# A change to a kernel

A Trainium2 kernel in raw Bass. Each change is traced through the code before it is run; then its result is given, and at the end why.

## The kernel

This version passes the check below. Parts that the changes do not touch are left out, as marked.

~~~python
import concourse.bass as bass
from concourse import mybir
from contextlib import ExitStack
F32 = mybir.dt.float32
F32R = mybir.dt.float32r
BF16 = mybir.dt.bfloat16
I32 = mybir.dt.int32
ACT = mybir.ActivationFunctionType
ALU = mybir.AluOpType
AX = mybir.AxisListType
P = 128
B, S, D = 8, 256, 256
# ... lines 13 to 15 left out
W = 512
NW = T // W
# ... lines 18 to 27 left out
Q_COL, K_COL = 0, KC * P
CONV_Q, CONV_K = 2 * KC * P, 2 * KC * P + CK * P
WV_COL = CONV_K + CK * P
WO_COL = WV_COL + VC * D
HEAD_COLS = WO_COL + VC * D
PIECES = 4
PIECE = HEAD_COLS // PIECES
PAIRS = HK // 2
STEPS = 2 * NW
AFT_EPS, AFT_FLOOR = 1.1920929e-07, 1e-6
NH, HD = 32, 8
HPG = 32 // HD
NG = NH // HPG
RING2 = 4
FAR = 1e30
GK, GC = 16, 32
NGC = S // GC
GLA_EPS = 1e-5
TRI = S + P
class Layer:
    def __init__(self, J, comb, R, E, act, gated, scale, router):
        self.J, self.comb, self.R, self.E = J, comb, R, E
        self.act, self.gated, self.scale, self.router = act, gated, scale, router
        self.ncomb = comb[1] - comb[0]
        self.cols = (2 if gated else 1) * KC * P + D
        self.softmax = 16 if E == 16 else 8
class Stage:
    def __init__(self, kind, name, before):
        self.kind, self.name = kind, name
        self.f = FFNS[name] if kind == 'ffn' else None
        (self.pieces, self.steps, self.prods, self.ln, self.lnp, self.tr, self.route, self.l0, self.soft, self.xd) = before
FFNS = {
    'L0': Layer(J=L0_E + 1, comb=(1, L0_E + 1), R=L0_E, E=8, act=ACT.Silu, gated=True, scale=0.5, router=0),
    'L1': Layer(J=14, comb=(3, 14), R=L1_E, E=8, act=ACT.Silu, gated=True, scale=0.5, router=1),
    'AFT': Layer(J=L1_DFF // P, comb=(0, 0), R=0, E=0, act=ACT.Silu, gated=True, scale=1.0, router=None),
    'L2': Layer(J=L2_E + L2_SH, comb=(L2_SH, L2_SH + L2_E), R=L2_E, E=16, act=ACT.Gelu, gated=False, scale=0.5, router=2),
    'L3': Layer(J=17, comb=(0, 17), R=L3_E + 1, E=10, act=ACT.Silu, gated=True, scale=0.5, router=3),
}
MAXW = max(_f.J * _f.cols for _f in FFNS.values())
# ... lines 67 to 80 stand in the diff
def build(nc, d, out):
    with ExitStack() as ctx:
        def size_of(shape, dt):
            n = 2 if dt == BF16 else 4
            for s in shape[1:]:
                n *= s
            return -(-n // 64) * 64
        class Region:
            def __init__(self, lo, hi):
                self.hi, self.at = hi, lo
            def put(self, name, shape, dt=F32):
                t = nc.alloc_sbuf_tensor_at(name, shape, dt, offset=self.at)
                self.at += size_of(shape, dt)
                assert self.at <= self.hi, (name, self.at - self.hi)
                return t
        main = Region(-(-nc.sbuf_base // 64) * 64, nc.sbuf_usable_end)
        X = main.put('X', [P, NT, D])
        XTH = main.put('XTH', [P, KC, T], F32R)
        XTL = main.put('XTL', [P, KC, T], F32R)
        RAW = main.put('RAW', [P, RAW_SLOTS, RAW_COLS])
        IDZ = main.put('IDZ', [P, S])
        TAB = main.put('TAB', [P, 2, P])
        ID, BLK, ONE = TAB[:, 0, :], TAB[0:112, 1, 0:112], TAB[0:112, 1, 112:113]
        IDB = main.put('IDB', [P, P], BF16)
        CSH = main.put('CSH', [112, len(SHIFTS)], I32)
        RWR = main.put('RWR', [P, 4, KC, 16])
        RWH = main.put('RWH', [P, 4, KC, 16], F32R)
        RWL = main.put('RWL', [P, 4, KC, 16], F32R)
        EB = main.put('EB', [P, 8])
        ORD = main.put('ORD', [P, 16])
        PARTS = main.put('PARTS', [112, 2])
        ST6 = main.put('ST6', [P, NT, 6])
        MV = main.put('MV', [P, NT, 2])
        VE = main.put('VE', [P, 2 * NT])
        SD = main.put('SD', [P, 2 * NT])
        RS = main.put('RS', [P, 2 * NT])
        xn0 = main.at
        XN = main.put('XN', [P, NT, D])
        a0, a1 = main.at, nc.sbuf_usable_end
# ... lines 120 to 123 left out
        SEL = r.put('SEL', [112, 17 * P], BF16)
        HH = r.put('HH', [P, 2, W], F32R)
        HL = r.put('HL', [P, 2, W], F32R)
        LGF = r.put('LGF', [16, W])
# ... lines 128 to 135 left out
        GS = r.put('GS', [P, 2, W])
        HT = r.put('HT', [P, 2, W])
        HF = r.put('HF', [P, 2, W])
# ... lines 139 to 154 left out
        QS = r.put('QS', [P, W])
        KS = r.put('KS', [P, W])
# ... lines 157 to 167 left out
        QG = r.put('QG', [P, W])
        QH = r.put('QH', [P, W], F32R)
        QL = r.put('QL', [P, W], F32R)
        KH = r.put('KH', [P, W], F32R)
        KL = r.put('KL', [P, W], F32R)
        v0 = r.at
        VH = r.put('VH', [P, 2, W // P, D], F32R)
        VL = r.put('VL', [P, 2, W // P, D], F32R)
# ... lines 176 to 243 left out
        bank = [ctx.enter_context(nc.psum_tensor(f'bank{i}', [P, W], F32)) for i in range(8)]
# ... lines 245 to 256 left out
        xn_ready, turned, xt_hi, xt_lo = sem('xn_ready'), sem('turned'), sem('xt_hi'), sem('xt_lo')
        logits, lg_sb, lg_turned, lg_kept = sem('logits'), sem('lg_sb'), sem('lg_turned'), sem('lg_kept')
# ... lines 259 to 265 left out
        up_done, act_done, prod_done, h_done = sem('up_done'), sem('act_done'), sem('prod_done'), sem('h_done')
# ... lines 267 to 293 left out
        pieces = steps = prods = ln = lnp = tr = route = l0 = soft = xd = 0
        for s in STAGES:
            kind, _, name = s.partition(':')
            st = Stage(kind, name, (pieces, steps, prods, ln, lnp, tr, route, l0, soft, xd))
            if kind == 'ffn':
                pieces += st.f.J
                steps += NW * st.f.J
                prods += NW * st.f.ncomb * st.f.gated
                route += st.f.router is not None
                l0 += name == 'L0'
                soft += name in ('L1', 'L2', 'L3')
                xd += NW
            if name != 'AFT':
                ln += 1
                lnp += 2 if name in AHEAD_LAYERS else 1
                tr += 1
# ... lines 310 to 312 left out
            if kind == 'attn1':
                pieces += KC
                tr += 1
# ... lines 316 to 336 left out
        def xt(k, lo, n):
            return XTH[:, k, bass.ds(lo, n)], XTL[:, k, bass.ds(lo, n)]
        RING = (6, 7, 4, 5)
        HALF = NT // 2
# ... lines 341 to 344 left out
        def ln_moments(tiles):
# ... lines 346 to 348 left out
            part = slice(tiles[0], tiles[-1] + 1)
            nc.vector.tensor_scalar(VE[:, part], MV[:, part, 1], LN_EPS, None, ALU.add).then_inc(ln_var, 1)
        def ln_deviations(dve, tiles, before):
            dve.wait_ge(ln_sd, before + 1)
            part = slice(tiles[0], tiles[-1] + 1)
            step(nc.vector.reciprocal(RS[:, part], SD[:, part]))
        def ln_norm(tiles, dst):
            for t in tiles:
                nc.vector.tensor_scalar(dst(t), X[:, t, :], MV[:, t, 0:1], RS[:, t:t + 1],
                                        ALU.subtract, ALU.mult).then_inc(xn_ready, 1)
# ... lines 359 to 364 left out
        def ln_scalar(act, tiles, before):
            act.wait_ge(ln_var, before + 1)
            part = slice(tiles[0], tiles[-1] + 1)
            nc.scalar.activation(SD[:, part], VE[:, part], ACT.Sqrt).then_inc(ln_sd, 1)
        def turn_pair(o, src, p, slots):
            for k in range(KC):
                for q in range(2):
                    last = nc.tensor.transpose(o[:, (2 * k + q) * P:(2 * k + q + 1) * P],
                                               src[:, (2 * p + q) % slots, k * P:(k + 1) * P], ID)
# ... lines 374 to 378 left out
        def pair_low(dve, o, n, p):
            dve.wait_ge(xt_hi, n * HALF + p + 1)
            part = slice(p * 2 * P, (p + 1) * 2 * P)
            nc.vector.tensor_tensor(XTL[:, :, part], o[:, :].rearrange('p (k t) -> p k t', k=KC), f32(XTH[:, :, part]),
                                    ALU.subtract).then_inc(xt_lo, 1)
        def turn_tensor(pe, n, src, ready, before):
            for p in range(HALF):
                pe.wait_ge(ready, before + 2 * p + 2)
                if p >= len(RING):
                    pe.wait_ge(xt_lo, n * HALF + p - len(RING) + 1)
                turn_pair(bank[RING[p % len(RING)]], src, p, NT)
# ... lines 390 to 395 left out
        def logits_tensor(st, o, s):
            ff = st.f
            for k in range(KC):
                last = mm3(o[0:ff.E, :], (RWH[:, ff.router, k, 0:ff.E], RWL[:, ff.router, k, 0:ff.E]), xt(k, s * W, W),
                           k == 0, k == KC - 1)
            last.then_inc(logits, 1)
        def logits_kept(act, st, o, s):
            act.wait_ge(logits, 4 * st.route + s + 1)
            if st.route or s:
                act.wait_ge(lg_turned, 4 * st.route + s)
            nc.scalar.activation(LGF[0:st.f.E, :], o[0:st.f.E, :], ACT.Copy).then_inc(lg_sb, 1)
        def logits_turned(pe, st, o, s):
            E = st.f.E
            pe.wait_ge(lg_sb, 4 * st.route + s + 1)
# ... lines 410 to 412 left out
        def best_two(lo, hi, E):
# ... lines 414 to 418 left out
            for src, dst in ((le, rk), (cb, cb)):
                step(nc.vector.tensor_reduce(most, src, AX.X, ALU.max))
                step(nc.vector.tensor_tensor(dst, src, wide, ALU.is_ge))
                step(nc.vector.tensor_tensor(dst, dst, order, ALU.mult))
                step(nc.vector.tensor_reduce(most, dst, AX.X, ALU.max))
                step(nc.vector.tensor_tensor(dst, dst, wide, ALU.is_equal))
                if dst is rk:
                    step(nc.vector.scalar_tensor_tensor(cb, rk, -4.0, le, ALU.mult, ALU.add))
            step(nc.vector.tensor_tensor(rk, rk, cb, ALU.add))
        def soft_vector(dve, st, part):
            lo, hi = TILES[part]
            E = st.f.softmax
            dve.wait_ge(lg_kept, 4 * st.soft + (1, 4)[part])
# ... lines 432 to 434 left out
        def soft_scalar(act, st, part):
            lo, hi = TILES[part]
            E = st.f.softmax
            act.wait_ge(soft_in, 2 * st.soft + part + 1)
# ... lines 439 to 441 left out
        def best_vector(dve, st, part):
            lo, hi = TILES[part]
            E = st.f.softmax
            dve.wait_ge(soft_out, 2 * st.soft + part + 1)
# ... lines 446 to 448 left out
            step(nc.vector.tensor_tensor(le, le, SM[:, 1, lo:hi].unsqueeze(2).to_broadcast([P, hi - lo, E]), ALU.mult))
            best_two(lo, hi, E)
        def weigh_vector(dve, st, part):
            lo, hi = TILES[part]
            E, R = st.f.softmax, st.f.R
            cb = CB[:, lo:hi, 0:R]
            step(nc.vector.tensor_tensor(CB[:, lo:hi, 0:E], RK[:, lo:hi, 0:E], LE[:, lo:hi, 0:E], ALU.mult))
            for n in range(2):
                c = C3[:, lo:hi, n * R:(n + 1) * R]
                step(nc.vector.tensor_copy(c, cb))
                step(nc.vector.tensor_tensor(cb, cb, c, ALU.subtract))
            nc.vector.tensor_copy(C3[:, lo:hi, 2 * R:3 * R], cb).then_inc(comb_ready, 1)
        def comb_tensor(pe, st, n):
            lo, hi = COMB_TILES[n]
            rows = 3 * st.f.R
            pe.wait_ge(comb_ready, 2 * st.soft + min(n, 1) + 1)
            if n == 2:
                pe.wait_ge(comb_t, 3 * st.soft + 2)
            o = bank[5][:, :].bitcast(BF16)
            for t in range(lo, hi):
                last = nc.tensor.transpose(o[0:rows, (t - lo) * P:(t - lo + 1) * P], C3[:, t, 0:rows], IDB[:, :])
            last.then_inc(comb_turned, 1)
        def comb_scalar(act, st, n):
            lo, hi = COMB_TILES[n]
            rows = 3 * st.f.R
            act.wait_ge(comb_turned, 3 * st.soft + n + 1)
            nc.scalar.activation(CT3[0:rows, lo * P:hi * P], bank[5][:, :].bitcast(BF16)[0:rows, 0:(hi - lo) * P],
                                 ACT.Copy).then_inc(comb_t, 1)
        def route0_tensor(pe, st):
            pe.wait_ge(xt_lo, (st.tr + 1) * HALF)
# ... lines 479 to 501 left out
        def scores0_scalar(act, st):
            for half in range(2):
                act.wait_ge(sct_t, 2 * st.l0 + half + 1)
                for q in range(2):
                    last = nc.scalar.activation(SCT[:, (2 * half + q) * W:(2 * half + q + 1) * W],
                                                bank[4 + q][0:8, :], ACT.Copy)
                last.then_inc(sct_c, 1)
        def route0_vector(dve, st):
            dve.wait_ge(lg_turned, 4 * (st.route + 1))
            nc.vector.tensor_tensor(LG[:, :, 0:8], bank[4][:, 0:NT * 16].rearrange('p (t e) -> p t e', e=16)[:, :, 0:8],
                                    EB[:, :].unsqueeze(1).to_broadcast([P, NT, 8]), ALU.add).then_inc(l0_in, 1)
            dve.wait_ge(l0_out, st.l0 + 1)
            best_two(0, NT, L0_E)
            le, rk, cb = (t[:, :, 0:L0_E] for t in (LE, RK, CB))
            step(nc.vector.tensor_tensor(cb, le, rk, ALU.mult))
            step(nc.vector.tensor_scalar(rk, rk, 1.0, None, ALU.subtract))
            nc.vector.memset(CB[:, :, L0_E:8], -1.0)
            nc.vector.tensor_tensor(cb, cb, rk, ALU.add).then_inc(l0_score, 1)
        def search0_vector(dve, st, n):
            if n == 0:
                dve.wait_ge(score_in, 16 * L0_E * (st.l0 + 1))
                step(nc.vector.memset(LO[:, :], 0))
            step(nc.vector.tensor_tensor(CAND[:, :], LO[:, :], CSH[:, n:n + 1], ALU.bitwise_or))
            step(nc.vector.tensor_scalar(SG[:, :], SC[:, :], f32(CAND[:, :]), None, ALU.is_ge, ALU.add,
                                         accum_out=CNT[:, :]))
            nc.vector.tensor_scalar(FLG[:, :], CNT[:, :], float(L0_CAP), None, ALU.is_ge).then_inc(flags, 1)
            dve.wait_ge(nflags, len(SHIFTS) * st.l0 + n + 1)
            step(nc.vector.tensor_scalar(NF[:, :], bank[4][0:112, 0:1], 1.0, 1.0, ALU.max, ALU.subtract))
            step(nc.vector.tensor_scalar(INC[:, :], NF[:, :], float(1 << SHIFTS[n]), None, ALU.mult))
            step(nc.vector.tensor_tensor(LO[:, :], LO[:, :], INC[:, :], ALU.bitwise_or))
        def keep0_vector(dve, st):
            least = f32(LO[:, :])
            step(nc.vector.tensor_scalar(SG[:, :], SC[:, :], least, None, ALU.is_gt, ALU.add, accum_out=CNT[:, :]))
            step(nc.vector.tensor_scalar(CNT[:, :], CNT[:, :], -1.0, float(L0_CAP), ALU.mult, ALU.add))
            step(nc.vector.tensor_tensor(SG[:, :], SG[:, :], SC[:, :], ALU.mult))
            step(nc.vector.tensor_scalar(SC[:, :], SC[:, :], least, None, ALU.is_equal))
            step(nc.vector.tensor_tensor_scan(SQ[:, :], ONE.to_broadcast([112, T]), SC[:, :], 0.0, ALU.mult, ALU.add))
            step(nc.vector.scalar_tensor_tensor(SQ[:, :], SQ[:, :], CNT[:, :], SC[:, :], ALU.is_le, ALU.mult))
            step(nc.vector.scalar_tensor_tensor(SG[:, :], SQ[:, :], least, SG[:, :], ALU.mult, ALU.add))
            for n in range(2):
                step(nc.vector.tensor_copy(CT0[:, :], SG[:, :]))
                step(nc.vector.scalar_tensor_tensor(SG[:, :], CT0[:, :], PARTS[:, n:n + 1], SG[:, :], ALU.mult, ALU.add))
# ... lines 544 to 549 stand in the diff
            for m in range(2 if ff.gated else 1):
                for k in range(KC):
                    if before is not None and m == ff.gated and k == KC - 1:
                        pe.wait_ge(h_done, before + j)
                    col = j * ff.cols + (m * KC + k) * P
                    last = mm3(bank[2 * m + a][:, :], (WH[:, col:col + P], WL[:, col:col + P]), xt(k, tok, W), k == 0, k == KC - 1)
            return last
        def down_tensor(st, j, a, first, final):
            col = j * st.f.cols + st.f.cols - D
            for u in range(W // P):
                hid = slice(u * P, (u + 1) * P)
                last = mm3(bank[6 + u // 2][:, (u % 2) * D:(u % 2 + 1) * D],
                           (HH[:, a, hid], HL[:, a, hid]), (WH[:, col:col + D], WL[:, col:col + D]),
                           first and u % 2 == 0, final and u % 2 == 1)
            last.then_inc(down_done, 1)
        def round_tensor(pe, st, i, j0, steps, ahead):
            ff = st.f
            tok = at(nc.tensor, i, W, 0)
# ... lines 568 to 574 stand in the diff
                        pe.wait_ge(sel_in, 16 * (st.route + 1))
                        if st.name == 'L0':
                            pe.wait_ge(l0_comb, st.l0 + 1)
                        else:
# ... lines 579 to 585 stand in the diff
                    pe.wait_ge(h_ready, before + j)
                    down_tensor(st, j - 1, (j - 1) % 2, j - 1 == j0, False)
            pe.wait_ge(h_ready, before + ff.J)
            down_tensor(st, ff.J - 1, (ff.J - 1) % 2, ff.J - 1 == j0, True)
        def round_scalar(act, st, i, j0, steps, ahead):
            ff = st.f
            before = at(nc.scalar, i, ff.J - j0, steps - j0)
            for j in range(j0, ff.J):
# ... lines 594 to 604 stand in the diff
            prods = at(nc.vector, i, ff.ncomb, st.prods)
            for j in range(j0, ff.J):
                a = j % 2
                ahead(j, 0)
                weighted = ff.comb[0] <= j < ff.comb[1]
                dve.wait_ge(act_done, before + (j + 1))
                src = GS
                if ff.gated and weighted:
                    nc.vector.tensor_tensor(HT[:, a, :], GS[:, a, :], bank[2 + a][:, :], ALU.mult).then_inc(prod_done, 1)
# ... lines 614 to 629 stand in the diff
            for q in range(2):
                x = X[:, bass.ds(tile + 2 * q, 2), :]
                last = nc.vector.scalar_tensor_tensor(x, bank[6 + q][:, :].rearrange('p (t d) -> p t d', t=2),
                                                      st.f.scale, x, ALU.mult, ALU.add)
            return last
        def nothing(j, place):
            pass
        def rounds(eng, one_round, st, ahead):
            if st.name in AHEAD_LAYERS:
                one_round(eng, st, 0, 0, st.steps, ahead)
                with eng.Fori(1, NW) as i:
                    one_round(eng, st, i, 0, st.steps, nothing)
            elif st.name == 'L0':
                with eng.Fori(0, NW) as i:
                    one_round(eng, st, i, 1, st.steps + NW, nothing)
            else:
                with eng.Fori(0, NW) as i:
                    one_round(eng, st, i, 0, st.steps, nothing)
        def ffn_tensor(pe, st):
            tr, lead = st.tr * HALF, st.f.comb[0]
            def turn(p):
# ... lines 651 to 662 stand in the diff
                    comb_tensor(pe, st, 0)
                for what, n in AHEAD.get((j, place), ()):
# ... lines 665 to 675 stand in the diff
            if st.name == 'L0':
                turn_tensor(pe, st.tr, XN, xn_ready, st.ln * NT)
                route0_tensor(pe, st)
                def up(n):
                    up_tensor(pe, st, 0, n % 2, n * W).then_inc(up_done, 1)
                def down(n):
                    pe.wait_ge(h_ready, st.steps + n + 1)
                    if n:
                        pe.wait_ge(shared_done, NW * st.l0 + n)
                    down_tensor(st, 0, n % 2, True, True)
                pe.wait_ge(lg_sb, 4 * (st.route + 1))
                up(0)
                scores0_tensor(pe, st)
                up(1)
                for n in range(len(SHIFTS)):
                    if n < NW:
                        down(n)
                    count0_tensor(pe, st, n)
                    if n + 2 < NW:
                        up(n + 2)
            elif st.name == 'AFT':
                pe.wait_ge(xt_lo, tr)
            else:
                pe.wait_ge(consts, 3)
                for p in range(2):
                    turn(p)
                pe.wait_ge(xt_lo, tr + 2)
                logits_tensor(st, bank[5], 0)
                logits_turned(pe, st, bank[5][:, 0:64], 0)
                if not lead:
                    comb_tensor(pe, st, 0)
            rounds(pe, round_tensor, st, ahead)
        def ffn_scalar(act, st):
            lead = st.f.comb[0]
            def kept(s):
                act.wait_ge(lg_turned, 4 * st.route + s + 1)
                nc.scalar.activation(LG[:, 4 * s:4 * s + 4, 0:st.f.E], bank[5][:, 0:64].rearrange('p (t e) -> p t e', e=16)[:, :, 0:st.f.E],
                                     ACT.Copy).then_inc(lg_kept, 1)
            def ahead(j, place):
                if j == lead and lead and place == 0:
                    comb_scalar(act, st, 0)
                for what, n in AHEAD.get((j, place), ()):
                    if what == 'moments':
                        ln_scalar(act, range(*TILES[1]), st.lnp + 1)
                    if what == 'turn':
                        pair_high(act, bank[5], st.tr, n)
                    if what == 'logits':
                        logits_kept(act, st, bank[5], n)
                    if what == 'turn_logits':
                        kept(n)
                    if what == 'soft' and (n or lead):
                        soft_scalar(act, st, n)
                    if what == 'turn_comb':
                        comb_scalar(act, st, n)
            if st.name == 'L0':
                ln_scalar(act, range(NT), st.lnp)
                turn_scalar(act, st.tr)
                route0_scalar(act, st)
                for n in range(NW):
                    act.wait_ge(up_done, st.steps + n + 1)
                    nc.scalar.activation(GS[:, n % 2, :], bank[n % 2][:, :], ACT.Silu).then_inc(act_done, 1)
                    if n == 0:
                        scores0_scalar(act, st)
                    if n >= 2:
                        act.wait_ge(down_done, st.steps + n - 1)
                    act.wait_ge(h_done, st.steps + n + 1)
                    nc.scalar.activation(HH[:, n % 2, :], HF[:, n % 2, :], ACT.Copy).then_inc(hh_done, 1)
            elif st.name != 'AFT':
                ln_scalar(act, range(*TILES[0]), st.lnp)
                for p in range(2):
                    pair_high(act, bank[6 + p], st.tr, p)
                logits_kept(act, st, bank[5], 0)
                kept(0)
                if not lead:
                    soft_scalar(act, st, 0)
                    comb_scalar(act, st, 0)
            rounds(act, round_scalar, st, ahead)
        def ffn_vector(dve, st):
            lead = st.f.comb[0]
            def norm(s):
                if s > 1:
# ... lines 757 to 762 stand in the diff
                    if what == 'soft':
                        soft_vector(dve, st, n)
                    if what == 'best':
                        best_vector(dve, st, n)
                    if what == 'weigh':
                        weigh_vector(dve, st, n)
                    if what == 'moments':
                        ln_moments(range(*TILES[1]))
                    if what == 'norm':
                        if n == 1:
                            ln_deviations(dve, range(*TILES[1]), st.lnp + 1)
                        norm(n)
                    if what == 'turn':
                        pair_low(dve, bank[5], st.tr, n)
            if st.name == 'L0':
                ln_vector(dve, st)
                turn_vector(dve, st.tr)
                route0_vector(dve, st)
                def hidden(n):
                    dve.wait_ge(act_done, st.steps + n + 1)
                    nc.vector.tensor_tensor(HF[:, n % 2, :], GS[:, n % 2, :], bank[2 + n % 2][:, :], ALU.mult).then_inc(h_done, 1)
                    if n >= 2:
                        dve.wait_ge(down_done, st.steps + n - 1)
                    dve.wait_ge(hh_done, st.steps + n + 1)
                    nc.vector.tensor_tensor(HL[:, n % 2, :], HF[:, n % 2, :], f32(HH[:, n % 2, :]), ALU.subtract).then_inc(h_ready, 1)
                hidden(0)
                hidden(1)
                for n in range(len(SHIFTS)):
                    if n < NW:
                        dve.wait_ge(down_done, st.steps + n + 1)
                        add_result(st, n * (W // P)).then_inc(shared_done, 1)
                    search0_vector(dve, st, n)
                    if n + 2 < NW:
                        hidden(n + 2)
                keep0_vector(dve, st)
                dve.wait_ge(shared_done, NW * (st.l0 + 1))
            elif st.name != 'AFT':
                first, others = range(*TILES[0]), range(*TILES[1])
                ln_sums(first)
                ln_moments(first)
                ln_deviations(dve, first, st.lnp)
                norm(0)
                for p in range(2):
                    pair_low(dve, bank[6 + p], st.tr, p)
                ln_sums(others)
                if not lead:
                    soft_vector(dve, st, 0)
                    best_vector(dve, st, 0)
                    weigh_vector(dve, st, 0)
            rounds(dve, round_vector, st, ahead)
        def decay0_tensor(pe, st):
            pe.wait_ge(xt_lo, (st.tr + 1) * HALF)
            pe.wait_ge(a_split, 2)
            for n in range(NW):
                for k in range(KC):
                    last = mm3(bank[n][0:2 * HK, :], (WBGH[:, k, :], WBGL[:, k, :]), xt(k, n * W, W), k == 0, k == KC - 1)
# ... lines 819 to 822 left out
        def attn0_tensor(pe, st):
            decay0_tensor(pe, st)
            with pe.Fori(0, PAIRS) as i:
# ... lines 826 to 852 left out
                for s in range(STEPS):
# ... lines 854 to 863 left out
                    for q, col in enumerate((Q_COL, K_COL)):
                        for k in range(KC):
                            last = mm3(bank[q][:, :], weights(hh, col + k * P), xt(k, n * W, W), k == 0, k == KC - 1)
# ... lines 867 to 873 left out
                    for t in range(W // P):
                        for k in range(KC):
                            last = mm3(bank[4 + t // 2][:, (t % 2) * D:(t % 2 + 1) * D], xt(k, n * W + t * P, P),
# ... lines 877 to 888 left out
        def attn0_scalar(act, st):
            act.wait_ge(gates_t, 1)
            for n in range(NW):
                last = nc.scalar.activation(BG[:, n * W:(n + 1) * W], bank[n][0:2 * HK, :], ACT.Sigmoid, bias=BGB[:, :])
# ... lines 893 to 932 left out
        def attn0_vector(dve, st):
# ... lines 934 to 939 left out
            with dve.Fori(0, PAIRS) as i:
# ... lines 941 to 943 left out
                def weigh(s):
                    dve.wait_ge(dec_done, done + (s + 1))
                    dve.wait_ge(sc_done, done + (s + 1))
                    for b in range(2):
                        last = nc.vector.tensor_tensor(PF[:, b, :], bank[6 + b][:, 0:TRI], DEC[:, b, :], ALU.mult)
# ... lines 949 to 952 left out
                def add(s):
                    tile = (s % NW) * (W // P)
# ... lines 955 to 959 left out
                for s in range(STEPS):
# ... lines 961 to 972 left out
                    if s:
                        weigh(s - 1)
                        scores_lo(s - 1)
                    for b in range(2):
                        t0 = n * W + b * S
                        nc.vector.tensor_tensor_scan(DEC[:, b, 0:S], BB[:, hh, t0:t0 + S], IDZ[:, :], 0.0, ALU.mult, ALU.add)
                        last = nc.vector.tensor_tensor_scan(DEC[:, b, S:TRI], BB[:, hh, t0 + P:t0 + S], IDZ[:, 0:P], 0.0,
                                                            ALU.mult, ALU.add)
# ... lines 981 to 988 left out
                    nc.vector.tensor_tensor(QG[:, :], QS[:, :], GB[:, hh, n * W:(n + 1) * W], ALU.mult).then_inc(qg_done, 1)
                    if s:
                        add(s - 1)
                weigh(STEPS - 1)
                scores_lo(STEPS - 1)
                add(STEPS - 1)
        def attn0_pool(pool, st):
            def piece_lo(parity, slot, split):
                part = slice(slot * PIECE, (slot + 1) * PIECE)
                pool.wait_ge(w_hi, split)
                nc.gpsimd.tensor_tensor(HWL[:, parity, part], RAW[:, slot, 0:PIECE], f32(HWH[:, parity, part]),
# ... lines 1000 to 1007 left out
            with pool.Fori(0, PAIRS) as i:
                done = nc.gpsimd.snap(i * STEPS)
                for s in range(STEPS):
                    hh, n = divmod(s, NW)
                    for q, (src, hi, lo) in enumerate(((QG, QH, QL), (KS, KH, KL))):
                        pool.wait_ge(qk_hi, done * 2 + (2 * s + q + 1))
                        nc.gpsimd.tensor_tensor(lo[:, :], src[:, :], f32(hi[:, :]), ALU.subtract).then_inc(qk_ready, 1)
                    piece_lo(1 - hh, n, done + (st.pieces + PIECES * (hh + 1) + n + 1))
                    if n == 0:
                        nxt = nc.gpsimd.snap(i * 2 + (hh + 1))
                        nc.gpsimd.tensor_copy(HBIAS[:, 1 - hh, :].unsqueeze(1), CBIAS[:, bass.ds(nxt, 1), :]).then_inc(bias_in, 1)
        def attn0_sync(sp, st):
# ... lines 1020 to 1031 left out
            with sp.Fori(0, PAIRS) as i:
                for hh in range(2):
                    for q in range(PIECES):
                        sp.wait_ge(w_ready, i * (2 * PIECES) + (st.pieces + PIECES * (hh + 1) + q - RAW_SLOTS + 1))
                        sp.dma_start(RAW[:, q, 0:PIECE],
                                     d['wheads'][bass.ds(i * (2 * PIECES) + (PIECES * (hh + 1) + q), 1), :, :].rearrange('a p c -> p (a c)')
                                     ).then_inc(raw_in[q], 16)
                    sp.wait_ge(pv_done, i * STEPS + (NW * hh + NW))
                    sp.dma_start(BB[:, 1 - hh, :], dgates[bass.ds(i * 2 + (hh + 1), 1), :].to_broadcast([P, T])).then_inc(spread[1 - hh], 16)
                    sp.dma_start(GB[:, 1 - hh, :], dgates[bass.ds(i * 2 + (hh + HK + 1), 1), :].to_broadcast([P, T])).then_inc(spread[1 - hh], 16)
        def attn1_tensor(pe, st):
            turn_tensor(pe, st.tr, XN, rms_ready, 0)
            pe.wait_ge(w_ready, st.pieces + KC)
            pe.wait_ge(xt_lo, (st.tr + 1) * HALF)
# ... lines 1046 to 1067 left out
            turn_tensor(pe, st.tr + 1, XN, y_ready, 0)
        def attn1_scalar(act, st):
# ... lines 1070 to 1074 left out
            turn_scalar(act, st.tr)
# ... lines 1076 to 1099 left out
            turn_scalar(act, st.tr + 1)
        def attn1_vector(dve, st):
            dve.wait_ge(rms_sum, NT)
            nc.vector.tensor_scalar(VE[:, 0:NT], VE[:, 0:NT], 1.0 / D, AFT_EPS, ALU.mult, ALU.add).then_inc(rms_var, 1)
            dve.wait_ge(rms_sd, 1)
            step(nc.vector.reciprocal(RS[:, 0:NT], SD[:, 0:NT]))
            for t in range(NT):
                dve.wait_ge(x_plus, t + 1)
                nc.vector.tensor_scalar(XN[:, t, :], XN[:, t, :], RS[:, t:t + 1], None, ALU.mult).then_inc(rms_ready, 1)
            turn_vector(dve, st.tr)
# ... lines 1110 to 1115 left out
            nc.vector.tensor_scalar(VE[:, :], VE[:, :], 1.0 / D, AFT_EPS, ALU.mult, ALU.add).then_inc(qk_var, 1)
# ... lines 1117 to 1119 left out
            def weigh(t):
                dve.wait_ge(aft_w, t + 1)
                nc.vector.tensor_tensor(WF[:, t % 2, 0:D], WF[:, t % 2, D:2 * D], VS[:, t, :], ALU.mult).then_inc(aft_wv, 1)
            def divide(t):
# ... lines 1124 to 1126 left out
                step(nc.vector.tensor_tensor(NUM[:, :], DEN[:, :], bank[t % 4][:, 0:D], ALU.mult))
                nc.vector.tensor_tensor(XN[:, t, :], NUM[:, :], QKS[:, t, 0:D], ALU.mult).then_inc(y_ready, 1)
            weigh(0)
            weigh(1)
            dve.wait_ge(aft_q, 1)
            for t in range(NT):
                divide(t)
                if t + 2 < NT:
                    weigh(t + 2)
            turn_vector(dve, st.tr + 1)
# ... lines 1137 to 1144 left out
        def attn2_tensor(pe, st):
            def project(b):
                tok = at(nc.tensor, b, S, 0)
                for m in range(3):
                    for c in range(KC):
                        for k in range(KC):
                            col = slice(k * D + c * P, k * D + (c + 1) * P)
                            last = mm3(bank[(0, 1, 6)[m]][:, c * S:(c + 1) * S], (AWH[:, m, col], AWL[:, m, col]), xt(k, tok, S), k == 0, k == KC - 1)
                    last.then_inc(proj_done, 1)
            def heads(b):
# ... lines 1155 to 1164 left out
                def place(g):
# ... lines 1166 to 1169 left out
                    rows = slice(32 * (g % 4), 32 * (g % 4) + 32)
                    for m in range(2):
                        o = bank[g % 2][:, m * S:(m + 1) * S]
                        nc.tensor.matmul(o, REP[rows, 2 * m, :], QKH[rows, m, g // 4, :], start=True, stop=False)
                        last = nc.tensor.matmul(o, REP[rows, 2 * m + 1, :], QKL[rows, m, g // 4, :], start=False, stop=True)
                    last.then_inc(rows_done, 1)
                def scores(h):
                    g, rows = h // HPG, slice(32 * (h % HPG), 32 * (h % HPG) + 32)
# ... lines 1178 to 1186 left out
                    q, k = QKX[rows, g, 0, :], QKX[rows, g, 1, :]
                    nc.tensor.matmul(o[:, 0:P], q[:, 0:P], k[:, 0:P], start=True, stop=True)
                    nc.tensor.matmul(o[:, P:TRI], q[:, P:S], k[:, 0:S], start=True, stop=True).then_inc(s_done, 1)
                def turn(h):
# ... lines 1191 to 1209 left out
                place(0)
                turn_values()
                for n in range(NH + 4):
                    if n % HPG == 1 and n // HPG + 1 < NG:
                        place(n // HPG + 1)
                    if n < NH:
                        scores(n)
                    if 0 <= n - 2 < NH:
                        turn(n - 2)
# ... lines 1219 to 1225 left out
            def output(b):
                pe.wait_ge(o_lo, at(nc.tensor, b, 1, 1))
                for t in range(2):
                    for c in range(KC):
                        part = slice(t * P, (t + 1) * P)
                        last = mm3(bank[5][:, t * D:(t + 1) * D], (OTH[:, c, part], OTL[:, c, part]),
                                   (AWH[:, 3, c * D:(c + 1) * D], AWL[:, 3, c * D:(c + 1) * D]), c == 0, c == KC - 1)
                last.then_inc(o_done, 1)
            pe.wait_ge(xt_lo, (st.tr + 1) * HALF)
# ... lines 1235 to 1243 left out
        def attn2_scalar(act, st):
# ... lines 1245 to 1253 left out
            def heads(b):
# ... lines 1255 to 1257 left out
                def rows(g):
                    act.wait_ge(rows_done, groups + (g + 1))
                    nc.scalar.activation(QKX[:, g, :, :], bank[g % 2][:, :].rearrange('p (m t) -> p m t', m=2), ACT.Copy).then_inc(rows_sb, 1)
                rows(0)
                for n in range(NH):
# ... lines 1263 to 1270 left out
                        if n % HPG == 1 and n // HPG + 1 < NG:
                            rows(n // HPG + 1)
# ... lines 1273 to 1280 left out
        def attn2_vector(dve, st):
# ... lines 1282 to 1287 left out
            def heads(b):
                n0 = at(nc.vector, b, NH, 0)
                one = at(nc.vector, b, 1, 1)
                def mask(h):
                    for n, part in enumerate((slice(0, P), slice(P, TRI))):
                        last = nc.vector.tensor_tensor_reduce(out=SX[:, h % RING2, part], in0=bank[4 + h % 3][:, part], in1=FMASK[:, part],
# ... lines 1294 to 1326 left out
                nc.vector.tensor_tensor(ON[:, :, :], ON[:, :, :], bank[4][:, :].rearrange('p (c t) -> p c t', c=KC),
                                        ALU.mult).then_inc(o_norm, 1)
                dve.wait_ge(o_hi, one)
                nc.vector.tensor_tensor(OTL[:, :, :], ON[:, :, :], f32(OTH[:, :, :]), ALU.subtract).then_inc(o_lo, 1)
            def output(b):
# ... lines 1332 to 1336 left out
                x = X[:, bass.ds(at(nc.vector, b, 2, 0), 2), :]
# ... lines 1338 to 1354 left out
        def attn3_tensor(pe, st):
            pe.wait_ge(xt_lo, (st.tr + 1) * HALF)
# ... lines 1357 to 1374 left out
            with pe.Fori(0, B) as i:
# ... lines 1376 to 1385 left out
                nc.tensor.matmul(bank[5][:, 0:D], AT[:, 0:P], XN[:, bass.ds(tile, 1), :].rearrange('p a d -> p (a d)'), start=True, stop=True)
                nc.tensor.matmul(bank[5][:, D:2 * D], AT[:, P:S], XN[:, bass.ds(tile, 1), :].rearrange('p a d -> p (a d)'), start=True, stop=False)
                nc.tensor.matmul(bank[5][:, D:2 * D], AT[:, S:TRI], XN[:, bass.ds(tile + 1, 1), :].rearrange('p a d -> p (a d)'),
# ... lines 1389 to 1395 left out
                for t in range(2):
                    for c in range(KC):
                        part = slice(t * P, (t + 1) * P)
                        last = mm3(bank[7][:, t * D:(t + 1) * D], (GTH[:, c, part], GTL[:, c, part]),
# ... lines 1400 to 1417 left out
        def attn3_vector(dve, st):
            step(nc.vector.memset(KCH[:, :, :], 0.0))
            dve.wait_ge(ga_sb, 1)
            for c in range(NGC):
                part = slice(c * GC, (c + 1) * GC)
                last = nc.vector.tensor_tensor_scan(CP[:, part], GA[:, part], KCH[:, 0, part], 1.0, ALU.mult, ALU.add)
            step(last)
            step(nc.vector.reciprocal(CI[:, :], CP[:, :]))
            step(nc.vector.tensor_tensor(KD[:, :], GKS[:, :], CI[:, :], ALU.mult))
            dve.wait_ge(gq_sb, 1)
            step(nc.vector.tensor_tensor(QD[:, :], GQ[:, :], CP[:, :], ALU.mult))
            for c in range(NGC):
                if c:
                    step(nc.vector.tensor_scalar(KCH[:, c, 0:c * GC], KCH[:, c - 1, 0:c * GC], CP[:, c * GC - 1:c * GC], None, ALU.mult))
# ... lines 1432 to 1435 left out
            with dve.Fori(0, B) as i:
                one = nc.vector.snap(i + 1)
                tile = nc.vector.snap(i * 2)
                nc.vector.tensor_scalar(QB[:, :], QD[:, :], GMASK[:, bass.ds(i, 1)], None, ALU.mult).then_inc(gqb, 1)
                dve.wait_ge(gs_done, one)
                nc.vector.tensor_tensor(AT[:, :], bank[4][:, 0:TRI], TMASK[:, :], ALU.mult).then_inc(gs_masked, 1)
# ... lines 1442 to 1444 left out
                nc.vector.tensor_copy(OS[:, bass.ds(tile, 2), :], OB[:, :, :])
                dve.wait_ge(gg_done, one)
                xg = XG[:, bass.ds(tile, 2), :]
                nc.vector.tensor_tensor(xg, bank[7][:, :].rearrange('p (t d) -> p t d', t=2), xg, ALU.add).then_inc(gg_sum, 1)
            dve.wait_ge(gg_var, NT)
            step(nc.vector.tensor_scalar(VE[:, 0:NT], VE[:, 0:NT], 1.0 / D, GLA_EPS, ALU.mult, ALU.add))
# ... lines 1451 to 1453 left out
            for t in range(NT):
                step(nc.vector.scalar_tensor_tensor(OS[:, t, :], OS[:, t, :], RS[:, t:t + 1], GG[:, :], ALU.mult, ALU.mult))
                dve.wait_ge(gg_silu, t // 2 + 1)
                step(nc.vector.tensor_tensor(OS[:, t, :], OS[:, t, :], SL[:, t, :], ALU.mult))
# ... lines 1458 to 1472 left out
        def load_pieces(sp, st, src, count, cols):
            for j in range(count):
# ... lines 1475 to 1477 left out
                sp.dma_start(RAW[:, n % RAW_SLOTS, 0:cols], src[j, :, :]).then_inc(raw_in[n % RAW_SLOTS], 16)
# ... lines 1479 to 1523 left out
        def _(pool):
            for st in stages:
# ... lines 1526 to 1537 left out
                if st.kind == 'ffn':
                    rows = 112 if st.name == 'L0' else 3 * st.f.R
                    if rows:
                        pool.dma_start(SEL[0:rows, 0:st.f.ncomb * P], d['sel' + st.name]).then_inc(sel_in, 16)
# ... lines 1542 to 1545 left out
        def _(pe):
            pe.wait_ge(ld_c, 112)
            for st in stages:
                if st.kind == 'ffn':
                    ffn_tensor(pe, st)
                if st.kind in ('attn0', 'attn2', 'attn3'):
                    turn_tensor(pe, st.tr, XN, xn_ready, st.ln * NT)
# ... lines 1553 to 1561 left out
        def _(act):
            for st in stages:
# ... lines 1564 to 1567 left out
                if st.kind in ('attn0', 'attn2', 'attn3'):
                    turn_scalar(act, st.tr)
# ... lines 1570 to 1579 left out
        def _(dve):
# ... lines 1581 to 1586 left out
            for st in stages:
# ... lines 1588 to 1593 left out
                if st.kind in ('attn0', 'attn2', 'attn3'):
                    turn_vector(dve, st.tr)
# ... lines 1596 to 1603 left out
def kernel(**a):
# ... lines 1605 to 1609 left out
    def padded(w, rows):
        return np.concatenate([w, np.zeros((rows - w.shape[0],) + w.shape[1:], w.dtype)])
# ... lines 1612 to 1614 left out
    def selector(rows, width, expert_of):
        s = np.zeros((rows, width), np.float32)
# ... lines 1617 to 1627 left out
    assert FFNS['L1'].comb == ((n - L1_E * L1_I) // P, n // P)
# ... lines 1629 to 1700 left out
~~~

## The check

Each version is built for the chip and then run in the instruction-level simulator with its race detector on. The run must end, and the outputs must be finite and agree with the reference within bounds. A version can fail by a data race, a semaphore race, a deadlock, NaN or inf, wrong values, a read of memory that it has not written, or a refusal by the build. The simulator fills memory that was never written with NaN and refuses most reads of bytes that still belong to an earlier tile. The race detector takes semaphore waits and drains, with what follows from them, as order. Queue order serves between TensorE's matmuls and transposes, except in the row-tile case below; on another engine it does not order a compute instruction's write after an earlier compute instruction's read, whatever the distance. It also counts as data races, when nothing orders them, two engines on one PSUM bank and 32-partition quadrant, reads included; two matmuls from different row tiles of one tiling mode into one bank and quadrant; and two Pool instructions in which different Q7 cores both read or both write the same 16 partitions, the cores being counted from each operand's start partition. A wait on an engine's compute instruction covers its earlier compute instructions. Most reads of SBUF or PSUM bytes last written under another tensor's name are refused, padding included.

## Change 1, to the kernel above

~~~diff
--- before.py
+++ after.py
@@ -67,14 +67,13 @@
 RAW_SLOTS, RAW_COLS = 4, 768
 AHEAD_LAYERS = ('L1', 'L2', 'L3')
 AHEAD = {
-    (0, 1): [('soft', 0)], (1, 1): [('best', 0), ('weigh', 0)], (2, 1): [('moments', 1)],
-    (3, 1): [('norm', 1)], (4, 0): [('turn', 2)], (4, 1): [('turn', 3)],
-    (5, 0): [('norm', 2), ('logits', 1)], (5, 1): [('turn', 4)], (6, 0): [('turn_logits', 1)],
-    (6, 1): [('turn', 5), ('norm', 3)], (7, 0): [('turn', 6)], (7, 1): [('logits', 2)], (8, 0): [('turn_logits', 2)],
-    (8, 1): [('turn', 7)], (9, 0): [('logits', 3)], (9, 1): [('turn_logits', 3)], (10, 0): [('soft', 1)],
-    (10, 1): [('best', 1)], (11, 1): [('weigh', 1)], (13, 0): [('turn_comb', 1)], (13, 1): [('turn_comb', 2)],
+    (0, 2): [('soft', 0)], (1, 2): [('best', 0)], (2, 2): [('moments', 1)], (3, 2): [('norm', 1)],
+    (4, 0): [('turn', 2)], (4, 1): [('turn', 3)], (4, 2): [('norm', 2)], (5, 0): [('logits', 1)], (5, 1): [('turn_logits', 1)],
+    (6, 0): [('turn', 4)], (6, 1): [('turn', 5)], (6, 2): [('norm', 3)], (7, 0): [('logits', 2)], (7, 1): [('turn_logits', 2)],
+    (8, 0): [('turn', 6)], (8, 1): [('turn', 7)], (9, 0): [('logits', 3)], (9, 1): [('turn_logits', 3)], (9, 2): [('soft', 1)],
+    (10, 2): [('best', 1)], (11, 2): [('weigh', 1)], (13, 0): [('turn_comb', 1)], (13, 1): [('turn_comb', 2)],
 }
-HEAD_STEPS = ('soft', 'best', 'weigh')
+HEAD_STEPS = ('soft', 'best')
 TILES = ((0, 4), (4, 16))
 COMB_TILES = ((0, 4), (4, 12), (12, 16))
 STAGES = ['ffn:L0','attn0','ffn:L0','ffn:L1','attn1','ffn:AFT','ffn:L1','ffn:L2','attn2','ffn:L2','ffn:L3','attn3','ffn:L3']
@@ -544,6 +543,10 @@
             nc.vector.tensor_copy(CT0[:, :], SG[:, :]).then_inc(l0_comb, 1)
         def at(eng, b, scale, plus):
             return b * scale + plus if isinstance(b, int) else eng.snap(b * scale + plus)
+        def comb_bank(ff, i, j):
+            if not ff.gated:
+                return bank[2 + j % 2]
+            return bank[4] if isinstance(i, int) else bank[4 + j % 2]
         def up_tensor(pe, st, j, a, tok, before=None):
             ff = st.f
             pe.wait_ge(w_ready, st.pieces + j + 1)
@@ -568,7 +571,7 @@
             before = at(nc.tensor, i, ff.J - j0, steps - j0)
             for j in range(j0, ff.J):
                 ahead(j, 0)
-                reused = ff.comb[0] <= j < ff.comb[1] and (j > j0 or not isinstance(i, int))
+                reused = ff.comb[0] < j < ff.comb[1] and isinstance(i, int) and ff.gated
                 last = up_tensor(pe, st, j, j % 2, tok, before if reused else None)
                 if ff.comb[0] <= j < ff.comb[1]:
                     if j == ff.comb[0]:
@@ -579,7 +582,7 @@
                             pe.wait_ge(comb_t, 3 * st.soft + (1 if isinstance(i, int) else 3))
                     rows, ct = (112, CT0) if st.name == 'L0' else (3 * ff.R, CT3)
                     part = slice((j - ff.comb[0]) * P, (j - ff.comb[0] + 1) * P)
-                    last = nc.tensor.matmul(bank[4][:, :], SEL[0:rows, part], ct[0:rows, bass.ds(tok, W)], start=True, stop=True)
+                    last = nc.tensor.matmul(comb_bank(ff, i, j)[:, :], SEL[0:rows, part], ct[0:rows, bass.ds(tok, W)], start=True, stop=True)
                 last.then_inc(up_done, 1)
                 ahead(j, 1)
                 if j > j0:
@@ -594,11 +597,12 @@
                 ahead(j, 0)
                 act.wait_ge(up_done, before + (j + 1))
                 nc.scalar.activation(GS[:, j % 2, :], bank[j % 2][:, :], ff.act).then_inc(act_done, 1)
+                ahead(j, 1)
                 if j >= j0 + 2:
                     act.wait_ge(down_done, before + (j - 1))
                 act.wait_ge(h_done, before + (j + 1))
                 nc.scalar.activation(HH[:, j % 2, :], HF[:, j % 2, :], ACT.Copy).then_inc(hh_done, 1)
-                ahead(j, 1)
+                ahead(j, 2)
         def round_vector(dve, st, i, j0, steps, ahead):
             ff = st.f
             before = at(nc.vector, i, ff.J - j0, steps - j0)
@@ -614,16 +618,17 @@
                     dve.wait_ge(prod_done, prods + (j - ff.comb[0] + 1))
                     src = HT
                 if weighted:
-                    nc.vector.tensor_tensor(HF[:, a, :], src[:, a, :], bank[4][:, :], ALU.mult).then_inc(h_done, 1)
+                    nc.vector.tensor_tensor(HF[:, a, :], src[:, a, :], comb_bank(ff, i, j)[:, :], ALU.mult).then_inc(h_done, 1)
                 elif ff.gated:
                     nc.vector.tensor_tensor(HF[:, a, :], src[:, a, :], bank[2 + a][:, :], ALU.mult).then_inc(h_done, 1)
                 else:
                     nc.vector.tensor_copy(HF[:, a, :], src[:, a, :]).then_inc(h_done, 1)
+                ahead(j, 1)
                 if j >= j0 + 2:
                     dve.wait_ge(down_done, before + (j - 1))
                 dve.wait_ge(hh_done, before + (j + 1))
                 nc.vector.tensor_tensor(HL[:, a, :], HF[:, a, :], f32(HH[:, a, :]), ALU.subtract).then_inc(h_ready, 1)
-                ahead(j, 1)
+                ahead(j, 2)
             dve.wait_ge(down_done, before + ff.J)
             add_result(st, at(nc.vector, i, W // P, 0)).then_inc(x_done, 1)
         def add_result(st, tile):
@@ -651,12 +656,10 @@
                 pe.wait_ge(xn_ready, st.ln * NT + 2 * p + 2)
                 if p == 2:
                     pe.wait_ge(comb_t, 3 * st.soft + 1)
-                if p in (3, 6):
+                if p in (3, 5, 7):
                     pe.wait_ge(xt_lo, tr + p)
-                if p == 4:
-                    pe.wait_ge(lg_sb, 4 * st.route + 2)
-                if p in (5, 7):
-                    pe.wait_ge(lg_kept, 4 * st.soft + (p - 1) // 2)
+                if p in (4, 6):
+                    pe.wait_ge(lg_kept, 4 * st.soft + p // 2)
                 turn_pair(bank[5] if p >= 2 else bank[6 + p], XNR, p, 4)
             def ahead(j, place):
                 if j == lead and lead and place == 0:
@@ -665,11 +668,9 @@
                     if what == 'turn':
                         turn(n)
                     if what == 'logits':
-                        pe.wait_ge(xt_lo, tr + (4, 7, 8)[n - 1])
+                        pe.wait_ge(xt_lo, tr + 2 * n + 2)
                         logits_tensor(st, bank[5], n)
                     if what == 'turn_logits':
-                        if n == 1:
-                            pe.wait_ge(xt_lo, tr + 5)
                         logits_turned(pe, st, bank[5][:, 0:64], n)
                     if what == 'turn_comb':
                         comb_tensor(pe, st, n)
@@ -757,6 +758,8 @@
                     dve.wait_ge(turned, st.tr * HALF + 2 * s)
                 ln_norm(range(4 * s, 4 * s + 4), lambda t: XNR[:, t % 4, :])
             def ahead(j, place):
+                if j == lead - 1 and place == 2:
+                    weigh_vector(dve, st, 0)
                 for what, n in AHEAD.get((j, place), ()):
                     if what in HEAD_STEPS and not (n or lead):
                         continue
~~~

### Trace

1. The hunks in order.
 - `AHEAD`: a third place, 2, appears. Head and norm work moves to it, bank 5 turn/logits work is re-spaced, and `weigh 0` leaves the table. `HEAD_STEPS` loses `'weigh'`.
 - `comb_bank`: bank 4 in the gated unrolled round, banks 4/5 in gated loops, banks 2/3 in ungated layers.
 - `round_tensor`: `reused` is narrowed, and the comb matmul goes to `comb_bank`.
 - `round_scalar`: place 1 moves before HH, and place 2 follows it.
 - `round_vector`: the comb read uses `comb_bank`; place 1 falls between HF and HL, and place 2 follows HL.
 - `turn(p)` and PE `ahead`: changed waits on `xt_lo` and `lg_kept`.
 - `ffn_vector.ahead`: `if j == lead - 1 and place == 2: weigh_vector(dve, st, 0)` stands before the table loop.

2. Banks 4/5 in a gated loop. Does comb j overwrite a bank still being read? At trip j-1 PE executes `pe.wait_ge(h_ready, before + j)` with its own j, so HL of step j-2 is finished before up j. HF of j-2 precedes that HL on DVE, so bank `4 + j % 2` is free. For j = 5, bank 5 was last read by HF 3, and trip 4 waited for h_ready before+4. The round ends with `pe.wait_ge(h_ready, before + ff.J)`, so the first two steps of the next trip are free whatever J's parity.

3. Bank 5 entering the loop. The unrolled round leaves it to `comb_scalar` n=2 at (13, 1). The loop's first weighted step waits for `comb_t` at 3*soft+3, after that ACT read. For L1 this is j=3, which writes bank 5. L0 waits for `l0_comb`, posted by DVE after its search, which covers its bank 4 reads. The earlier score copies on ACT precede the score data on which DVE waited with `score_in`; part of that chain is left out.

4. The gated unrolled round. Bank 4 is written at every weighted j. For j > comb[0], `up_tensor` waits for h_done before+j, meaning HF j-1 has read bank 4. The first weighted j has no predecessor in this round. Earlier DVE reads lie behind the xn/xt and comb waits. This closes.

5. Ungated L2. With `gated` False only m=0 exists, so up writes banks 0/1 and leaves 2/3 idle. Comb j reuses the bank of j-2, ordered as in step 2. On entry, the first comb waits for `comb_t`, an ACT instruction after all attn2 ACT work, and PE has waited for `xn_ready` from DVE. The operands are PE to PSUM and DVE reading SBUF plus one PSUM tensor, which is legal.

6. The bank 5 schedule, with p, n and waits.
 - (4,0) turn 2 needs xn_ready 6 (norm 1 at (3,2) gives 8) and comb_t.
 - (4,1) turn 3 needs xt_lo 3, from DVE at (4,0).
 - (5,0) logits 1 needs xt_lo 4, both pairs of tokens 512 to 1023.
 - (5,1) turns logits after lg_sb 2, which follows ACT's read of bank 5.
 - (6,0) turn 4 needs lg_kept 2; (6,1) turn 5 needs xt_lo 5.
 - (7,0) logits 2 needs xt_lo 6; (8,0) turn 6 needs lg_kept 3; (8,1) turn 7 needs xt_lo 7; (9,0) logits 3 needs xt_lo 8.
 Each new writer of bank 5 therefore waits for its last reader.

7. XNR slots. norm 2 at (4,2) waits for turned 4, meaning pairs 0..3, which PE issued by (4,1). norm 3 at (6,2) waits for turned 6, reached at (6,1). Both are met.

8. Can the new places block each other? DVE at (4,1) waits for ACT's high half at (4,1), which now precedes HH 4. PE issues that turn before its h_ready wait. `down_done` at j=4 needs step 2, issued in PE's trip 3. ACT at (9,2) waits for soft_in from DVE at (9,2), which waits for lg_kept 4 from ACT at (9,1). There is no cycle. `weigh 1` at (11,2) precedes turn_comb 1 at (13,0).

9. `weigh 0` for each layer. It reads RK and LE: `CB = RK * LE`. RK comes from `best_two`, called by `best_vector`. `best 0` is in the table at (1, 2).
 - L3: lead 0, so the condition never holds and the head performs best and weigh.
 - L1: lead 3, so weigh runs at (2,2), one step after best. PE needs comb_ready at (3,0), and DVE reaches it without PE's step 3.
 - L2: lead is `L2_SH`, whose value is in a left-out line.

10. What do the printed lines say about L2_SH? In the passing code weigh 0 sat at (1,1) and comb at (lead, 0). With lead 1, PE at (1,0) would wait for comb_ready, while DVE could reach (1,1) only after up 1, a deadlock. With lead 0, the comb range would start at 0 and the head would run everything. A nonzero lead is therefore at least 2. The old packing of best and weigh into one place fits lead 2 exactly, and so does writing the new place as `lead - 1`: with every nonzero lead at 3 or more, a fixed (2, 2) would have served. That is evidence about the value, not proof.

11. L2 with lead 2, by hand. At DVE j=1, place 2, `1 == lead - 1`, so `weigh_vector` executes first. Only then does the loop reach `('best', 0)`. The multiply reads RK[:, 0:4, 0:16] before this stage's `best_two` has produced it. LE is ordered: ACT's soft work at (0,2) precedes its act_done 2, on which DVE has waited. What RK holds is the question.

12. Earlier writers of RK under that name. L0 calls `best_two(0, NT, L0_E)` with an E=8 layer, and L1 uses `softmax` 8. L2's softmax is 16. At the first L2, columns 8 to 15 have no printed writer, and columns 0 to 7 hold L1's ranks. The SBUF region is also laid out per stage kind, so those bytes may last carry an attn1 name. Initialisation lines, if any, are left out. Without one, the read meets unwritten bytes or another tensor's bytes; with one, the weights are finite but wrong.

13. With lead 3 or 4 the order is sound: weigh at (2,2) or (3,2) follows best at (1,2), and comb at (lead, 0) finds comb_ready. Even for lead 4, PE issues comb before turn 2 inside the same `ahead`, whose comb_t wait then passes.

14. Weighing. The bank split, the bank 5 waits and the three places all close. The one exposed spot is weigh placed ahead of best in the same DVE place, which bites exactly when L2_SH is 2, the value the old and new schedules suggest. The forecast is a failure at the first L2, by a read of RK columns not written there; NaN or wrong weights rank behind it. A pass remains quite possible if L2_SH is larger.

Verdict before the run: it reads memory that it has not written, or goes out of bounds (chance of passing: 42 in 100).

### Result

The version read memory that it had not written, or went out of bounds.

~~~text
RuntimeError: Attempt to read data for sbuf tensor RK_77 (id: 34) accessed memory that's partially uninitialized
~~~

## Trying a fix

Step 11 found it, given its likely lead of 2 for L2, and step 12 names the bytes: sbuf tensor `RK_77`, partially uninitialized, read by the multiply of `weigh_vector`. The repair runs weigh after the table loop, so `('best', 0)` always precedes it.

~~~diff
--- before.py
+++ after.py
@@ -759,6 +759,4 @@
                 ln_norm(range(4 * s, 4 * s + 4), lambda t: XNR[:, t % 4, :])
             def ahead(j, place):
-                if j == lead - 1 and place == 2:
-                    weigh_vector(dve, st, 0)
                 for what, n in AHEAD.get((j, place), ()):
                     if what in HEAD_STEPS and not (n or lead):
@@ -778,4 +776,6 @@
                     if what == 'turn':
                         pair_low(dve, bank[5], st.tr, n)
+                if j == lead - 1 and place == 2:
+                    weigh_vector(dve, st, 0)
             if st.name == 'L0':
                 ln_vector(dve, st)
~~~

`best_vector` now writes RK before `weigh_vector` reads it at j=1, and its `step` calls order the two. For L1 weigh merely follows `moments 1` at (2, 2), still before PE needs `comb_ready` at (3, 0). No wait on PE is added and no count changes. The remaining risk is a race on banks 2 to 5 in L2 or later stages, which the first failure hid; left-out lines keep that open. Chance of passing: 85 in 100.

The patched version passed the check.

The pass confirms that weigh placed after the table loop cures the fault; no order beyond the data flow is added, and the three places and the bank split stay. In L1, weigh 0 now follows `moments 1` at (2, 2). `L2_SH` is not printed, but only with a lead of 2 do best 0 and weigh 0 share a place, so only then can the patch change which of them comes first. The failure and the pass together therefore give 2. The patched version was not run on a chip.

## Why change 1 failed

The deciding rule is data flow in the code: the ranks must be computed before they are weighed. Before the change the table itself kept that order, with `(1, 1): [('best', 0), ('weigh', 0)]` in one list. A chip would be harmed too: by the code, the expert weights of tiles 0 to 3 would be formed from whatever RK held. No chip run of the failing version was made.

The trace in hindsight. Steps 9 to 12 decided it, from the new place of weigh to the partly unwritten RK.

Step 3 names only L1, but its `comb_t` wait covers L3 too: there it stands at j=0, before j=1 writes bank 5.

Steps 10 and 11 rested on an inferred `L2_SH` of 2, which the failure and the pass of the patched version bear out. Step 12 left initialisation open; the message settles that at least part of RK was unwritten. The bank and XNR closures in steps 2 to 7 apply unchanged to the patched version, which passed.

To carry over. When a step leaves a schedule table for a hard-coded condition in the same callback, check for each layer's parameter whether it can fall before its producer's place or in the same one, and in a shared place which of the two the callback issues first.
